# A change to a kernel

A Trainium2 kernel in raw Bass. Each change is traced through the code before it is run; then its result is given, and at the end why.

## The inputs

From the reference program:

~~~python
kernel_name = 'mk_metaformer_d1_conv_nchw2048_r4_f9501d'
_drawn_inputs = setup_inputs
def setup_inputs(seed: int=0):
    np.random.seed(seed)
    _w = jnp.asarray
    def _rec_inputs():
        import jax
        import jax.numpy as jnp
        _gk = jax.random.key(seed)
        x = -0.0003929 + 0.9999 * jax.random.normal(jax.random.fold_in(_gk, 1), (4, 512, 16, 32), jnp.float32)
        return x
    x = _rec_inputs()
    def _L0_conv_setup():
        import jax, jax.numpy as jnp
        import numpy as np
        B, L, H, D = (4, 512, 16, 32)
        KERNEL_SIZES = (3, 7, 15)
        C = H * D
        def _causal_dwconv(x_flat, w):
            k = w.shape[-1]
            return jax.lax.conv_general_dilated(x_flat, w, window_strides=(1,), padding=[(k - 1, 0)], dimension_numbers=('NCH', 'OIH', 'NCH'), feature_group_count=x_flat.shape[1])
        key = jax.random.key(seed)
        k0, k1, k2, k3, k4 = jax.random.split(key, 5)
        x = jax.random.normal(k0, (B, L, H, D), dtype=jnp.float32)
        w3 = jax.random.normal(k1, (C, 1, 3), dtype=jnp.float32) * 0.02
        w7 = jax.random.normal(k2, (C, 1, 7), dtype=jnp.float32) * 0.02
        w15 = jax.random.normal(k3, (C, 1, 15), dtype=jnp.float32) * 0.02
        bound = 1.0 / np.sqrt(3 * D)
        w_mix = jax.random.uniform(k4, (D, 3 * D), dtype=jnp.float32, minval=-bound, maxval=bound)
        return {'x': x, 'w3': w3, 'w7': w7, 'w15': w15, 'w_mix': w_mix}
    _L0_conv_all = _L0_conv_setup()
    _L0_conv_in = {k: v for k, v in _L0_conv_all.items() if k in ('w3', 'w7', 'w15', 'w_mix')}
    del _L0_conv_all
    def _L0_ffn_setup():
        import jax, jax.numpy as jnp
        import numpy as np
        NUM_EXPERTS = 8
        TOP_K = 2
        FFN_DIM = 512
        HIDDEN_DIM = 1024
        key = jax.random.key(seed)
        k0, k1, k2, k3, k4 = jax.random.split(key, 5)
        scale = 0.02
        return {'hidden_states': jax.random.normal(k0, (2, 256, FFN_DIM), dtype=jnp.float32), 'gate_w': jax.random.normal(k1, (NUM_EXPERTS, FFN_DIM), dtype=jnp.float32) * scale, 'w1': jax.random.normal(k2, (NUM_EXPERTS, FFN_DIM, HIDDEN_DIM), dtype=jnp.float32) * scale, 'w2': jax.random.normal(k3, (NUM_EXPERTS, HIDDEN_DIM, FFN_DIM), dtype=jnp.float32) * scale, 'w3': jax.random.normal(k4, (NUM_EXPERTS, FFN_DIM, HIDDEN_DIM), dtype=jnp.float32) * scale}
    _L0_ffn_all = _L0_ffn_setup()
    _L0_ffn_in = {k: v for k, v in _L0_ffn_all.items() if k in ('gate_w', 'w1', 'w2', 'w3')}
    del _L0_ffn_all
    return {'x': x, 'L0_conv_w3': _L0_conv_in['w3'], 'L0_conv_w7': _L0_conv_in['w7'], 'L0_conv_w15': _L0_conv_in['w15'], 'L0_conv_w_mix': _L0_conv_in['w_mix'], 'L0_ffn_gate_w': _L0_ffn_in['gate_w'], 'L0_ffn_w1': _L0_ffn_in['w1'], 'L0_ffn_w2': _L0_ffn_in['w2'], 'L0_ffn_w3': _L0_ffn_in['w3']}
def setup_inputs(seed=0):
    import zlib
    import numpy as np
    out = dict(_drawn_inputs(seed))
    spreads = {}
    factors = {'L0_conv_w3': 4.47, 'L0_conv_w7': 3.127}
    for name, (base, spread) in spreads.items():
        noise = np.random.default_rng([zlib.crc32(name.encode()), seed]).standard_normal(out[name].shape)
        drawn = base * np.exp(spread * noise) if base else spread * noise
        out[name] = jnp.asarray(drawn.astype(out[name].dtype))
    for name, factor in factors.items():
        out[name] = (out[name] * factor).astype(out[name].dtype)
    return out
~~~

## The kernel

This version passes the check below. Parts that the changes do not touch are left out, as marked.

~~~python
from contextlib import ExitStack
import concourse.bass as bass
from concourse import mybir
F32 = mybir.dt.float32
F32R = mybir.dt.float32r
I32 = mybir.dt.int32
ALU = mybir.AluOpType
ACT = mybir.ActivationFunctionType
AX_X = mybir.AxisListType.X
P = 128
NB = 4
L = 512
NQ = L // P
D = 32
NBLK = 16
TAPS = (3, 7, 15)
NS = len(TAPS)
LAGS = tuple(NQ * -(-(k + NQ - 1) // NQ) for k in TAPS)
TAP_AT = tuple(NBLK * sum(LAGS[n + 1:]) for n in range(NS))
PAD = max(LAGS) // NQ - 1
WB = 3
WC = 2 * LAGS[1] * D + LAGS[2] * D
XB = 4
NT = NBLK
E = 8
TILES = NT * 2 + E - 1
SLOT_TILES = 2 * -(-(TILES + 2) // 2)
UNITS = 6
TOKENS = NT * P
EPS_C = 1e-6
EPS_T = 1e-5
LONG = 5
STEPS = NS * LONG + NBLK - LONG
ORDER = (0, 1, 5, 2, 6, 3, 7, 4) + tuple(range(8, NT))
BATCHES = ((0, 8), (8, 12), (12, NT))
KB = 1024
RAW = (0, 8 * KB)
W_AT = 16 * KB
XT_AT = W_AT + 128 * KB
F_AT = XT_AT + 32 * KB
K_AT = F_AT + 16 * KB
HI_SLOT = (0, 1, 2, 3, 4, 14)
LO_SLOT = (5, 6, 7, 8, 13, 15)
RAW_SLOT = (9, 10, 11, 12)
HALO = NB * (PAD + P) * 4
def last_step(p):
    return NS * p + NS - 1 if p < LONG else p + 2 * LONG
def post_step(n):
    p = ORDER[n]
    return NS * LONG + p if p < LONG else last_step(p) + 1
def posts(t):
    return [n for n in range(NT) if post_step(n) == t]
def ended(t):
    return [p for p in range(NBLK) if last_step(p) == t]
def parts(t):
    if t < NS * LONG:
        order, head = (2 - t % NS,), NBLK - 1 - t // NS
    else:
        order, head = range(NS), NBLK - 1 - (t - 2 * LONG)
    return [(*divmod(NS * head + j, NBLK), j) for j in order]
def moment_bank(n):
    return 7 if n < BATCHES[0][1] and n % 2 else 4
def logit_bank(n):
    return 6 if BATCHES[1][0] <= n < BATCHES[1][1] else 5
def columns(t):
    return sum(LAGS[n] * D for n, _, _ in parts(t))
def metaformer(nc, xt, taps_d, mix_d, gate_d, units, out):
    with ExitStack() as ctx:
        def at(name, byte, shape, dt=F32):
            with ExitStack() as s:
                if byte:
                    s.enter_context(nc.sbuf_tensor(f"under_{name}", [P, byte // 4], F32))
                return s.enter_context(nc.sbuf_tensor(name, shape, dt))
        def sem(name):
            return ctx.enter_context(nc.semaphore(name))
        xn_dram = nc.dram_tensor("xn_rows", [TOKENS, L], F32, kind="Internal").ap()
        rows_of = [out[P * n:P * n + P, :].rearrange("(b d) (q i) -> (d q) b i", b=NB, q=NQ) for n in range(NT)]
        xn_of = [xn_dram[P * n:P * n + P, :].rearrange("(b d) (q i) -> (d q) b i", b=NB, q=NQ) for n in range(NT)]
        xs_hi = at("xs_hi", W_AT, [P, NBLK, NB, PAD + P], F32R)
        xs_lo = at("xs_lo", W_AT + 40 * KB, [P, NBLK, NB, PAD + P], F32R)
        small_at = W_AT + NBLK * HALO
        taps = at("taps", small_at, [P, NBLK * sum(LAGS)])
        mixT = at("mixT", small_at + 2560, [P, NS, D])
        xs = [at(f"xs{n}", small_at + 2944 + 2 * KB * n, [P, NB, P]) for n in range(2)]
        wc_at = W_AT + 40 * KB + NBLK * HALO
        wc = [at(f"wc{n}", wc_at + 4 * WC * n, [P, WC]) for n in range(WB)]
        wc_hi = [at(f"wc_hi{n}", wc_at + 4 * WC * (WB + n), [P, WC], F32R) for n in range(WB)]
        wc_lo = [at(f"wc_lo{n}", wc_at + 4 * WC * (2 * WB + n), [P, WC], F32R) for n in range(WB)]
        xnT = [at(f"xnT{n}", wc_at + 12 * WC * WB + 2 * KB * n, [P, NQ, P]) for n in range(2)]
        w_raw = ([at(f"w_raw{k}", RAW[k], [P, 4, 512]) for k in range(2)]
                 + [at(f"w_raw{2 + k}", W_AT + 8 * KB * s, [P, 4, 512]) for k, s in enumerate(RAW_SLOT)])
        w_hi = [at(f"w_hi{k}", W_AT + 8 * KB * s, [P, 4, 512], F32R) for k, s in enumerate(HI_SLOT)]
        w_lo = [at(f"w_lo{k}", W_AT + 8 * KB * s, [P, 4, 512], F32R) for k, s in enumerate(LO_SLOT)]
        hot_gate = at("hot_gate", RAW[0], [P, 2 * NT, 2, SLOT_TILES], F32R)
        XT = [at(f"XT{r}", XT_AT + 2 * KB * r, [P, NB, P]) for r in range(NBLK)]
        row_hot = at("row_hot", XT_AT, [P, 2 * NT, P], F32R)
        hot = at("hot", XT_AT + 16 * KB, [P, 2 * NT, SLOT_TILES])
        hot_token = at("hot_token", XT_AT + 22016, [P, 2 * NT, SLOT_TILES], F32R)
        xg = at("xg", XT_AT + 28160, [P, NQ, P])
        y = at("y", XT_AT + 30208, [P, L])
        hT_hi = at("hT_hi", F_AT, [P, 2, 4, P], F32R)
        hT_lo = at("hT_lo", F_AT + 4 * KB, [P, 2, 4, P], F32R)
        xT_hi = at("xT_hi", F_AT + 8 * KB, [P, NQ, P], F32R)
        xT_lo = at("xT_lo", F_AT + 10 * KB, [P, NQ, P], F32R)
# ... lines 105 to 113 left out
        cursor = [K_AT]
        def keep(name, shape, dt=F32):
            size = 4
            for n in shape[1:]:
# ... lines 118 to 155 left out
        gate_lo = keep("gate_lo", [P, 2 * NT])
        bn6 = [keep(f"bn6_{n}", [P, NB, 6]) for n in range(4)]
        spread = [keep(f"spread{n}", [P, NB, NQ, 6]) for n in range(4)]
        mv = [keep(f"mv{n}", [P, NB, 2]) for n in range(6)]
        rs = [keep(f"rs{n}", [P, NB]) for n in range(6)]
        nb = [keep(f"nb{n}", [P, NB]) for n in range(6)]
        B = [ctx.enter_context(nc.psum_tensor(f"bank{n}", [P, 512], F32)) for n in range(8)]
        x_in = [sem(f"x_in{r}") for r in range(NBLK)]
        taps_in = [sem(f"taps_in{n}") for n in range(2)]
        mix_in, gate_in = sem("mix_in"), sem("gate_in")
        consts, pool_step, dve_step, mask_made = sem("consts"), sem("pool_step"), sem("dve_step"), sem("mask_made")
        pads = sem("pads")
        x_spread, x_hop, x_var, x_sd, x_scale = (sem("x_spread"), sem("x_hop"), sem("x_var"), sem("x_sd"),
                                                 sem("x_scale"))
        x_norm, x_hi_out, x_lo_out = sem("x_norm"), sem("x_hi_out"), sem("x_lo_out")
        wc_ready, wc_hi_out, wc_lo_out = sem("wc_ready"), sem("wc_hi_out"), sem("wc_lo_out")
        step_ps, resid = sem("step_ps"), sem("resid")
        t_spread, t_hop, t_var, t_sd, t_scale = (sem("t_spread"), sem("t_hop"), sem("t_var"), sem("t_sd"),
                                                 sem("t_scale"))
# ... lines 175 to 193 left out
        CONSTS = 8
        def high_half(eng, e, k):
            eng.wait_ge(raw_in[k], (e + 1) * 16)
            eng.activation(w_hi[k][:], w_raw[k][:], ACT.Copy).then_inc(hi_ready[k], 1)
        def low_half(eng, e, k):
            eng.wait_ge(hi_ready[k], e + 1)
            eng.tensor_tensor(w_lo[k][:], w_raw[k][:], w_hi[k][:], ALU.subtract).then_inc(lo_ready[k], 1)
        block = ctx.enter_context(nc.Block())
        @block.sync
        def _(sp):
            for r in range(NBLK):
                sp.dma_start(XT[r][:], xt[:, r, :, :]).then_inc(x_in[r], 16)
            def load_unit(e, k):
                sp.dma_start(w_raw[k][:], units[bass.ds(e, 1), k, :, :].rearrange("e p (c n) -> p (e c) n", c=4)
                             ).then_inc(raw_in[k], 16)
            for k in range(2):
                load_unit(0, k)
            def store_sum(p):
                sp.wait_ge(resid, p + 1)
                sp.dma_start(rows_of[ORDER.index(p)], XT[p][:]).then_inc(acc_st[p % 4], 16)
            for p in range(LONG - 1):
                store_sum(p)
            sp.dma_start(out[TOKENS:, :], XT[0][:].rearrange("p b i -> p (b i)")).then_inc(spare_st, 16)
            for t in range(NS * LONG, STEPS + 2):
                for p in ended(t - 1):
                    store_sum(p)
                for n in posts(t - 1):
                    sp.wait_ge(xn_ready, n + 1)
                    sp.dma_start(xn_of[n], xnb[n % XB][:]).then_inc(xn_st[n % XB], 16)
            sp.wait_ge(step_ps, STEPS)
            sp.wait_ge(wc_lo_out, STEPS)
            for k in range(2, UNITS):
                load_unit(0, k)
            sp.wait_ge(gate_ps, 1)
            with sp.Fori(1, E) as e:
                for k in range(UNITS):
                    sp.wait_ge(lo_ready[k], e)
                    load_unit(e, k)
            sp.wait_ge(tables_ready, 1)
            total = sp.value_load(all_tiles[0:1, 0:1], min_val=E, max_val=TILES)
            sp.wait_ge(y_st, total * 16)
            sp.sem_inc(all_added, 1)
        @block.gpsimd
        def _(pool):
            steps = [0]
            def then_next(ins):
                steps[0] += 1
                ins.then_inc(pool_step, 1)
                pool.wait_ge(pool_step, steps[0])
# ... lines 243 to 250 left out
            then_next(pool.affine_select(out=groups, in_=ones[:].rearrange("p (d q) -> p d q", q=NQ),
                                         compare_op=ALU.is_ge, fill=0.0, base=0,
                                         pattern=[[-NQ, D], [0, NQ]], channel_multiplier=1))
            pool.affine_select(out=groups, in_=groups, compare_op=ALU.is_ge, fill=0.0, base=NQ - 1,
                               pattern=[[NQ, D], [0, NQ]], channel_multiplier=-1).then_inc(consts, 1)
            def multiply_taps(t):
                if t >= WB:
                    pool.wait_ge(wc_lo_out, t - WB + 1)
                at_col = 0
                for n, blk, j in parts(t):
                    v, first = LAGS[n], TAP_AT[n] + LAGS[n] * blk
                    shape = [P, v // NQ, D, NQ]
                    ins = pool.tensor_tensor(
                        wc[t % WB][:, at_col:at_col + v * D].rearrange("p (a d q) -> p a d q", d=D, q=NQ),
                        taps[:, first:first + v].rearrange("p (a q) -> p a q", q=NQ).unsqueeze(2).broadcast_to(shape),
                        mixT[:, j, :].unsqueeze(1).unsqueeze(3).broadcast_to(shape), ALU.mult)
                    at_col += v * D
                ins.then_inc(wc_ready, 1)
            pool.wait_ge(taps_in[0], 16)
            pool.wait_ge(mix_in, 16)
            multiply_taps(0)
            pool.memset(xs_hi[:, :, :, 0:PAD].bitcast(F32), 0.0).then_inc(pads, 1)
            pool.memset(xs_lo[:, :, :, 0:PAD].bitcast(F32), 0.0).then_inc(pads, 1)
            multiply_taps(1)
            multiply_taps(2)
            pool.affine_select(out=below[:], in_=ones[:], compare_op=ALU.is_gt, fill=0.0, base=0,
# ... lines 277 to 286 left out
            def gather(index):
                pool.indirect_dma_start(
                    out=xg[:].rearrange("p q i -> p (q i)"), out_offset=None, in_=xn_dram,
                    in_offset=bass.IndirectOffsetOnAxis(ap=index, axis=0)).then_inc(xg_in, 16)
            def pool_tile(t, t1, t2, following):
                last = pool.value_load(tile_last[0:1, bass.ds(t, 1)], min_val=0, max_val=1)
                def next_expert(k):
                    with pool.If_ne(last.val, 0):
                        low_half(pool, following, k)
# ... lines 296 to 307 left out
                pool.indirect_dma_start(
                    out=out, out_offset=bass.IndirectOffsetOnAxis(ap=add_at[:, 0:1], axis=0),
                    in_=y[:], in_offset=None, compute_op=ALU.add).then_inc(y_st, 16)
            for n in range(XB):
                pool.wait_ge(xn_st[n], 16 * NT // XB)
            for n in range(4):
                pool.wait_ge(acc_st[n], 16 * NBLK // 4)
            pool.wait_ge(src_ready, 1)
            gather(src_i[:, 0:1])
# ... lines 317 to 323 left out
                live = pool.value_load(tile_expert[0:1, bass.ds(t, 1)], min_val=0, max_val=E)
                with pool.If_ne(live.val, 0):
                    pool_tile(t, pool.snap(t + 1), pool.snap(t + 2), live)
                    pool.nop()
        @block.scalar
        def _(act):
            split = TAP_AT[1]
            act.dma_start(taps[:, 0:split], taps_d[:, 0:split]).then_inc(taps_in[0], 16)
            act.dma_start(mixT[:], mix_d).then_inc(mix_in, 16)
            act.dma_start(taps[:, split:], taps_d[:, split:]).then_inc(taps_in[1], 16)
            act.dma_start(gateT[:], gate_d).then_inc(gate_in, 16)
            def wc_high(t):
                cols = slice(0, columns(t))
                act.wait_ge(wc_ready, t + 1)
                if t >= WB:
                    act.wait_ge(step_ps, t - WB + 1)
                act.activation(wc_hi[t % WB][:, cols], wc[t % WB][:, cols], ACT.Copy).then_inc(wc_hi_out, 1)
            def x_deviation(r):
                act.wait_ge(x_var, r + 1)
                act.wait_ge(consts, 1)
                act.activation(rs[4 + r % 2][:], mv[4 + r % 2][:, :, 1], ACT.Sqrt, bias=eps[:, 0:1], scale=1.0).then_inc(x_sd, 1)
            def x_normal(r):
                act.wait_ge(x_scale, r + 1)
                if r >= 2:
                    act.wait_ge(x_lo_out, r - 1)
                for b in range(NB):
                    ins = act.activation(xs[r % 2][:, b, :], XT[r][:, b, :], ACT.Identity,
                                         bias=nb[4 + r % 2][:, b:b + 1], scale=rs[4 + r % 2][:, b:b + 1])
                ins.then_inc(x_norm, 1)
                act.wait_ge(x_norm, r + 1)
                act.wait_ge(pads, 1)
                act.activation(xs_hi[:, r, :, PAD:], xs[r % 2][:], ACT.Copy).then_inc(x_hi_out, 1)
            def token_turned(n):
                act.wait_ge(xnT_ps, n + 1)
# ... lines 358 to 362 left out
            def deviation(n):
                act.wait_ge(t_var, n + 1)
                act.activation(rs[n % 4][:], mv[n % 4][:, :, 1], ACT.Sqrt, bias=eps[:, 1:2], scale=1.0).then_inc(t_sd, 1)
            def normal(n):
                act.wait_ge(t_scale, n + 1)
                if n >= XB:
                    act.wait_ge(xn_st[n % XB], 16 * (n // XB))
                    act.wait_ge(xnT_ps, n - XB + 1)
                for b in range(NB):
                    ins = act.activation(xnb[n % XB][:, b, :], XT[ORDER[n]][:, b, :], ACT.Identity,
                                         bias=nb[n % 4][:, b:b + 1], scale=rs[n % 4][:, b:b + 1])
                ins.then_inc(xn_ready, 1)
# ... lines 375 to 378 left out
            for t in range(STEPS + 3):
                if t + 1 < NBLK:
                    x_deviation(t + 1)
                    x_normal(t + 1)
                for n in posts(t - 2):
                    token_turned(n)
                for n in posts(t - 1):
                    deviation(n)
                for n in posts(t - 1):
                    normal(n)
                if t + 2 < STEPS:
                    wc_high(t + 2)
                for k, freed in ((0, 22), (1, 24)):
                    if t == freed + 1:
                        act.wait_ge(step_ps, freed)
                        high_half(act, 0, k)
            for k in range(2, UNITS):
                high_half(act, 0, k)
            act.wait_ge(ex_in, 1)
            act.activation(ex[:], ex[:], ACT.Exp).then_inc(ex_out, 1)
            act.wait_ge(xg_ps, 1)
            act.activation(xT_hi[:], B[6][:].rearrange("p (q i) -> p q i", i=P), ACT.Copy).then_inc(xT_hi_out, 1)
            def act_tile(t, following):
                last = act.value_load(tile_last[0:1, bass.ds(t, 1)], min_val=0, max_val=1)
                def next_expert(*ks):
                    with act.If_ne(last.val, 0):
                        for k in ks:
                            act.wait_ge(unit_done, t * UNITS + (k + 1))
                            high_half(act, following, k)
                def silu(j):
                    act.wait_ge(unit_done, t * UNITS + (2 * j + 1))
                    act.activation(h[:, j, :], B[2 * j][:], ACT.Silu).then_inc(silu_out, 1)
                def hi(j):
                    act.wait_ge(hT_ps, t * 2 + (j + 1))
                    act.activation(hT_hi[:, j, :, :], B[4 + j][:].rearrange("p (c n) -> p c n", n=P),
                                   ACT.Copy).then_inc(hT_hi_out, 1)
# ... lines 415 to 423 left out
                next_expert(3, 4)
                act.wait_ge(unit_done, t * UNITS + UNITS)
                if isinstance(t, int):
                    act.wait_ge(gate_ready, 1)
# ... lines 428 to 440 left out
        def _(pe):
            def x_moments(r):
                pe.wait_ge(x_spread, r + 1)
                pe.matmul(B[6 + r % 2][:, 0:NB * NQ * 6], sumq[:], spread[r % 2][:].rearrange("p b q s -> p (b q s)"),
                          start=True, stop=True).then_inc(x_hop, 1)
            def t_moments(n):
                pe.wait_ge(t_spread, n + 1)
                pe.matmul(B[moment_bank(n)][:, 0:NB * NQ * 6], sumq[:],
                          spread[2 + n % 2][:].rearrange("p b q s -> p (b q s)"),
                          start=True, stop=True).then_inc(t_hop, 1)
            def conv(t, between):
                pe.wait_ge(x_lo_out, min(t + 1, NBLK))
                pe.wait_ge(wc_lo_out, t + 1)
                p = t // NS if t < NS * LONG else t - 2 * LONG
                opens, closes = t >= NS * LONG or t % NS == 0, last_step(p) == t
                if opens and p >= 2:
                    pe.wait_ge(resid, p - 1)
                out_bank = B[p % 2][:].rearrange("p (b i) -> p b i", i=P)
                at_col = 0
                for m, (n, blk, _) in enumerate(parts(t)):
                    if m == 1:
                        between()
                    count, r = LAGS[n] // NQ, NBLK - 1 - blk
                    for a in range(count):
                        cols, at_x = slice(at_col, at_col + P), slice(PAD - a, PAD - a + P)
                        first = opens and m == 0 and a == 0
                        final = closes and m == len(parts(t)) - 1 and a == count - 1
                        pe.matmul(out_bank, wc_hi[t % WB][:, cols], xs_hi[:, r, :, at_x], start=first, stop=False)
                        pe.matmul(out_bank, wc_hi[t % WB][:, cols], xs_lo[:, r, :, at_x], start=False, stop=False)
                        ins = pe.matmul(out_bank, wc_lo[t % WB][:, cols], xs_hi[:, r, :, at_x], start=False, stop=final)
                        at_col += P
                ins.then_inc(step_ps, 1)
            def turn(n):
                pe.wait_ge(xn_ready, n + 1)
                if n >= 2:
                    pe.wait_ge(xnT_out, n - 1)
                for b in range(NB):
                    ins = pe.transpose(B[2 + n % 2][:, P * b:P * b + P], xnb[n % XB][:, b, :], ident[:])
                ins.then_inc(xnT_ps, 1)
            def logit(n):
# ... lines 481 to 484 left out
                ins.then_inc(logit_ps, 1)
            def count(g):
                pe.wait_ge(mask_ready, g + 1)
                first, stop = BATCHES[g]
# ... lines 489 to 497 left out
            for t in range(STEPS + 3):
                if t == NS * LONG:
                    pe.wait_ge(consts, CONSTS)
                    pe.wait_ge(gate_in, 16)
                if t + 2 < NBLK:
                    x_moments(t + 2)
                for n in posts(t - 3):
                    logit(n)
                for n in posts(t - 1):
                    t_moments(n)
                for g, (_, stop) in enumerate(BATCHES):
                    if t == post_step(stop - 1) + 4:
                        count(g)
                def turns():
                    for n in posts(t - 2):
                        turn(n)
                if t >= STEPS or len(parts(t)) == 1:
                    turns()
                if t < STEPS:
                    conv(t, turns)
            logit(NT - 1)
            count(len(BATCHES) - 1)
            for a in range(2 * NT):
                if a % NT == 0:
                    pe.wait_ge(slots_hot, a // NT + 1)
                ins = pe.matmul(B[7][:, 0:SLOT_TILES], row_hot[:, a, :], hot_token[:, a, :],
# ... lines 524 to 532 left out
            def turn_tokens(n):
                pe.wait_ge(xg_in, n * 16)
                for q in range(NQ):
                    ins = pe.transpose(B[6][:, P * q:P * q + P], xg[:, q, :], ident[:])
                ins.then_inc(xg_ps, 1)
            def product(bank, stat_hi, stat_lo, k, c, start, stop):
                hi, lo = w_hi[k][:, c, :], w_lo[k][:, c, :]
                pe.matmul(B[bank][:], stat_hi, hi, start=start, stop=False)
                pe.matmul(B[bank][:], stat_hi, lo, start=False, stop=False)
                return pe.matmul(B[bank][:], stat_lo, hi, start=False, stop=stop)
            def pe_tile(t, split):
                def up(k):
                    pe.wait_ge(lo_ready[k], split)
                    for c in range(4):
                        ins = product(k, xT_hi[:, c, :], xT_lo[:, c, :], k, c, c == 0, c == 3)
                    ins.then_inc(unit_done, 1)
                def turn_h(j):
                    pe.wait_ge(h_out, t * 2 + (j + 1))
                    for c in range(4):
                        ins = pe.transpose(B[4 + j][:, P * c:P * c + P], h[:, j, P * c:P * c + P], ident[:])
                    ins.then_inc(hT_ps, 1)
                def down(j, chunks):
                    for c in chunks:
                        ins = product(7, hT_hi[:, j, c, :], hT_lo[:, j, c, :], 4 + j, c,
                                      j == 0 and c == 0, j == 1 and c == 3)
                    return ins
# ... lines 559 to 585 left out
        def _(dve):
            steps = [0]
            def then_next(ins):
                steps[0] += 1
                ins.then_inc(dve_step, 1)
                dve.wait_ge(dve_step, steps[0])
            def spread_moments(rows, slot):
                for b in range(NB):
                    ins = dve.bn_stats(bn6[slot][:, b, :], rows[:, b, :])
# ... lines 595 to 598 left out
            def join_moments(bank, out_slot):
                for b in range(NB):
                    ins = dve.bn_aggr(mv[out_slot][:, b, :], B[bank][:, NQ * 6 * b:NQ * 6 * (b + 1)])
                return ins
            def scale_of(slot):
                then_next(dve.reciprocal(rs[slot][:], rs[slot][:]))
                return dve.scalar_tensor_tensor(out=nb[slot][:], in0=mv[slot][:, :, 0], scalar=-1.0, in1=rs[slot][:],
                                                op0=ALU.mult, op1=ALU.mult)
            def x_stats(r):
                dve.wait_ge(x_in[r], 16)
                if r >= 2:
                    dve.wait_ge(x_hop, r - 1)
                spread_moments(XT[r], r % 2).then_inc(x_spread, 1)
            def x_join(r):
                dve.wait_ge(x_hop, r + 1)
                join_moments(6 + r % 2, 4 + r % 2).then_inc(x_var, 1)
            def x_scales(r):
                dve.wait_ge(x_sd, r + 1)
                scale_of(4 + r % 2).then_inc(x_scale, 1)
            def x_low(r):
                dve.wait_ge(x_hi_out, r + 1)
                dve.wait_ge(pads, 2)
                dve.tensor_tensor(xs_lo[:, r, :, PAD:], xs[r % 2][:], xs_hi[:, r, :, PAD:], ALU.subtract).then_inc(x_lo_out, 1)
            def wc_low(t):
                cols = slice(0, columns(t))
                dve.wait_ge(wc_hi_out, t + 1)
                dve.tensor_tensor(wc_lo[t % WB][:, cols], wc[t % WB][:, cols], wc_hi[t % WB][:, cols],
                                  ALU.subtract).then_inc(wc_lo_out, 1)
            def add_conv(p):
                dve.wait_ge(step_ps, last_step(p) + 1)
                ins = dve.tensor_tensor(XT[p][:], B[p % 2][:].rearrange("p (b i) -> p b i", i=P), XT[p][:], ALU.add)
                ins.then_inc(resid, 1)
            def t_stats(n):
                dve.wait_ge(resid, ORDER[n] + 1)
                if n >= 2:
                    dve.wait_ge(t_hop, n - 1)
                spread_moments(XT[ORDER[n]], 2 + n % 2).then_inc(t_spread, 1)
            def t_join(n):
                dve.wait_ge(t_hop, n + 1)
                join_moments(moment_bank(n), n % 4).then_inc(t_var, 1)
            def t_scales(n):
                dve.wait_ge(t_sd, n + 1)
                scale_of(n % 4).then_inc(t_scale, 1)
# ... lines 642 to 649 left out
            def mask_batch(g):
                first, stop = BATCHES[g]
                tiles, n = slice(first, stop), stop - first
                lg, top = logits[:, tiles, :], top1[:, tiles]
                dve.wait_ge(logit_ps, stop)
                then_next(dve.tensor_copy(lg, B[logit_bank(first)][:, E * first:E * stop].rearrange("p (t e) -> p t e", e=E)))
                then_next(dve.tensor_reduce(top, lg, AX_X, ALU.max))
                then_next(pick_first(lg, top, masks[:, tiles, 0, :]))
                then_next(dve.scalar_tensor_tensor(out=rest[:, 0:n, :], in0=masks[:, tiles, 0, :], scalar=-3.0e38, in1=lg,
                                                   op0=ALU.mult, op1=ALU.add))
                then_next(dve.tensor_reduce(top2[:, 0:n], rest[:, 0:n, :], AX_X, ALU.max))
                pick_first(rest[:, 0:n, :], top2[:, 0:n], masks[:, tiles, 1, :]).then_inc(mask_ready, 1)
            def rank_batch(g):
                first, stop = BATCHES[g]
                tiles, pairs, n = slice(first, stop), slice(2 * first, 2 * stop), stop - first
                dve.wait_ge(count_ps, g + 1)
                then_next(dve.tensor_copy(counts[:, :, tiles, :], B[7][:, 0:2 * P].rearrange(
                    "p (v t e) -> p v t e", v=2, e=E)[:, :, tiles, :]))
                for m in range(first, stop):
                    then_next(dve.tensor_tensor(running[:, m + 1, :], running[:, m, :], counts[:, 1, m, :], ALU.add))
                then_next(dve.tensor_tensor(base[:, tiles, :], counts[:, 0, tiles, :], running[:, tiles, :], ALU.add))
                shape = [P, n, 2, E]
                then_next(dve.tensor_tensor(picked[:, tiles, :, :], masks[:, tiles, :, :],
                                            base[:, tiles, :].unsqueeze(2).broadcast_to(shape), ALU.mult))
                then_next(dve.tensor_reduce(rank[:, pairs], picked[:, tiles, :, :].rearrange("p t j e -> p (t j) e"),
                                            AX_X, ALU.add))
                then_next(dve.tensor_copy(rank_i[:, 2, pairs], rank[:, pairs]))
                dve.tensor_scalar(rank_i[:, 0, pairs], rank_i[:, 2, pairs], 7, None, ALU.arith_shift_right)
                then_next(dve.tensor_scalar(rank_i[:, 1, pairs], rank_i[:, 2, pairs], P - 1, None, ALU.bitwise_and))
                then_next(dve.tensor_copy(rank_f[:, :, pairs], rank_i[:, 0:2, pairs]))
            def hot_rows(g):
                first, stop = BATCHES[g]
                pairs, n = slice(2 * first, 2 * stop), 2 * (stop - first)
                for p in range(first // 2, stop // 2):
                    dve.wait_ge(acc_st[p % 4], 16 * (p // 4 + 1))
                dve.wait_ge(spare_st, 16)
                return dve.tensor_tensor(row_hot[:, pairs, :], iota[:].unsqueeze(1).broadcast_to([P, n, P]),
                                         rank_f[:, 1, pairs].unsqueeze(2).broadcast_to([P, n, P]), ALU.is_equal)
# ... lines 688 to 709 left out
            for t in range(NS * LONG, STEPS + 2):
# ... lines 711 to 716 left out
                for n in posts(t - 1):
                    t_scales(n)
                if t + 1 < STEPS:
                    wc_low(t + 1)
                for g, (_, stop) in enumerate(BATCHES[:-1]):
                    if t == post_step(stop - 1) + 3:
                        mask_batch(g)
                    if t == post_step(stop - 1) + 4:
                        rank_batch(g)
                        hot_rows(g)
                if t == 24:
                    low_half(dve, 0, 0)
            mask_batch(len(BATCHES) - 1)
            rank_batch(len(BATCHES) - 1)
            hot_rows(len(BATCHES) - 1)
            cnt = running[:, NT, :]
            then_next(dve.tensor_tensor(over[:], cnt.unsqueeze(2).broadcast_to([P, E, 16]),
                                        thresholds[:].unsqueeze(1).broadcast_to([P, E, 16]), ALU.is_gt))
            then_next(dve.tensor_reduce(ntile[:], over[:], AX_X, ALU.add))
            then_next(dve.tensor_scalar(ntile[:], ntile[:], 1.0, None, ALU.max))
            then_next(dve.tensor_tensor(upto[:], earlier[:], ntile[:].unsqueeze(1).broadcast_to([P, E, E]), ALU.mult))
            then_next(dve.tensor_reduce(start_t[:], upto[:], AX_X, ALU.add))
            then_next(dve.tensor_tensor(picked[:], masks[:], start_t[:].unsqueeze(1).unsqueeze(1)
                                        .broadcast_to([P, NT, 2, E]), ALU.mult))
            then_next(dve.tensor_reduce(tile_f[:], picked[:].rearrange("p t j e -> p (t j) e"), AX_X, ALU.add))
            then_next(dve.tensor_tensor(tile_f[:], tile_f[:], rank_f[:, 0, :], ALU.add))
            for p in range(8, NBLK):
                dve.wait_ge(acc_st[p % 4], 16 * (p // 4 + 1))
            for k in range(2):
                tiles, pairs = slice(8 * k, 8 * k + 8), slice(NT * k, NT * k + NT)
                shape = [P, NT, SLOT_TILES]
                then_next(dve.tensor_tensor(hot[:, pairs, :], iota[:, 0:SLOT_TILES].unsqueeze(1).broadcast_to(shape),
                                            tile_f[:, pairs].unsqueeze(2).broadcast_to(shape), ALU.is_equal))
                shape = [P, NT // 2, 2, SLOT_TILES]
                dve.tensor_tensor(hot_token[:, pairs, :].rearrange("p (t j) s -> p t j s", j=2),
                                  hot[:, pairs, :].rearrange("p (t j) s -> p t j s", j=2),
                                  tokid[:, tiles].unsqueeze(2).unsqueeze(3).broadcast_to(shape),
                                  ALU.mult).then_inc(slots_hot, 1)
            then_next(dve.tensor_tensor(end[:], start_t[:], ntile[:], ALU.add))
            then_next(dve.tensor_tensor(passed[0:1], iota[0:1, 0:SLOT_TILES].unsqueeze(2).broadcast_to([1, SLOT_TILES, E]),
                                        end[0:1, :].unsqueeze(1).broadcast_to([1, SLOT_TILES, E]), ALU.is_ge))
            expert, live, following = (te[0:1, k, :] for k in range(3))
            then_next(dve.tensor_reduce(expert, passed[0:1], AX_X, ALU.add))
            low_half(dve, 0, 1)
            dve.wait_ge(slot_ps, 1)
            dve.tensor_scalar(src_i[:], B[7][:, 0:SLOT_TILES], 1.0, 0.0, ALU.subtract, ALU.max).then_inc(src_ready, 1)
            dve.tensor_copy(number[:], B[7][:, 0:SLOT_TILES])
            dve.tensor_scalar(live, expert, float(E), None, ALU.is_lt)
            then_next(dve.tensor_scalar(following, expert, 1.0, None, ALU.add))
            dve.tensor_tensor(tile_expert[:], following[:, 0:TILES], live[:, 0:TILES], ALU.mult)
            dve.tensor_copy(all_tiles[:], end[0:1, E - 1:E])
            then_next(dve.tensor_scalar(expert, expert, float(E - 1), None, ALU.min))
            dve.tensor_tensor(tile_last[:], expert[:, 1:TILES + 1], expert[:, 0:TILES], ALU.subtract)
            then_next(dve.tensor_scalar(empty[:], number[:], 0.0, None, ALU.is_equal))
            then_next(dve.tensor_tensor(empty[:], empty[:], spare[:], ALU.mult))
            dve.scalar_tensor_tensor(out=dst_i[:], in0=number[:], scalar=-1.0, in1=empty[:],
                                     op0=ALU.add, op1=ALU.add).then_inc(tables_ready, 1)
            def xT_rest(n):
                dve.wait_ge(xT_hi_out, n)
                dve.tensor_tensor(xT_lo[:], B[6][:].rearrange("p (q i) -> p q i", i=P), xT_hi[:],
                                  ALU.subtract).then_inc(xT_lo_out, 1)
            dve.tensor_tensor(ex[:], logits[:],
                              top1[:].unsqueeze(2).broadcast_to([P, NT, E]), ALU.subtract).then_inc(ex_in, 1)
            total, rsum, psum2 = (soft[:, k, :] for k in range(3))
            dve.wait_ge(ex_out, 1)
# ... lines 782 to 798 left out
            def dve_tile(t, following):
                last = dve.value_load(tile_last[0:1, bass.ds(t, 1)], min_val=0, max_val=1)
                def next_expert(*ks):
                    with dve.If_ne(last.val, 0):
                        for k in ks:
                            low_half(dve, following, k)
                def gate_up(j):
                    dve.wait_ge(silu_out, t * 2 + (j + 1))
                    dve.wait_ge(unit_done, t * UNITS + (2 * j + 2))
                    dve.tensor_tensor(h[:, j, :], B[2 * j + 1][:], h[:, j, :], ALU.mult).then_inc(h_out, 1)
                def rest_of_hT(j):
                    dve.wait_ge(hT_hi_out, t * 2 + (j + 1))
                    dve.tensor_tensor(hT_lo[:, j, :, :], B[4 + j][:].rearrange("p (c n) -> p c n", n=P),
                                      hT_hi[:, j, :, :], ALU.subtract).then_inc(hT_lo_out, 1)
# ... lines 813 to 830 left out
def kernel(**inputs):
# ... lines 832 to 835 left out
    def unit(k):
        if k < 4:
            w = _np.asarray(inputs[("L0_ffn_w1", "L0_ffn_w3")[k % 2]])
            half = w[:, :, 512 * (k // 2):512 * (k // 2) + 512]
            return half.reshape(E, P, NQ * 512)
        half = _np.asarray(inputs["L0_ffn_w2"])[:, 512 * (k - 4):512 * (k - 4) + 512, :]
        return half.reshape(E, NQ, P, 512).transpose(0, 2, 1, 3).reshape(E, P, NQ * 512)
    def lagged(n, name):
        w, k = _np.asarray(inputs[name])[:, 0, :].reshape(NBLK, D, -1).transpose(1, 0, 2), TAPS[n]
        out = _np.zeros((D, NQ, NBLK, LAGS[n]), w.dtype)
        for p in range(NQ):
            out[:, p, :, p:p + k] = w[:, :, ::-1]
        return out.reshape(P, NBLK * LAGS[n])
    x = _np.asarray(inputs["x"])
    laid = {
        "x": x.reshape(NB, P, NQ, NBLK, D).transpose(4, 2, 3, 0, 1)[:, :, ::-1].reshape(P, NBLK, NB, P),
        "taps": _np.concatenate([lagged(n, f"L0_conv_w{TAPS[n]}") for n in (2, 1, 0)], axis=1),
        "mix": _np.repeat(_np.asarray(inputs["L0_conv_w_mix"]).reshape(D, NS, D).transpose(2, 1, 0), NQ, axis=0),
        "gate": _np.asarray(inputs["L0_ffn_gate_w"]).reshape(E, P, NQ).transpose(1, 2, 0),
        "units": _np.stack([unit(k) for k in range(UNITS)], axis=1),
    }
    nc = _bacc.Bacc("TRN2", target_bir_lowering=False, num_devices=1)
    arrays, args = {}, []
    for name, value in laid.items():
        a = _np.ascontiguousarray(value)
        arrays[f"in_{name}"] = a
        args.append(nc.dram_tensor(f"in_{name}", a.shape, _mybir.dt.from_np(a.dtype), kind="ExternalInput").ap())
    args.append(nc.dram_tensor("out_x", (TOKENS + P, L), F32, kind="ExternalOutput").ap())
    metaformer(nc, *args)
    r = _run(nc, [arrays], core_ids=[0])
    rows = r.results[0]["out_x"][:TOKENS].reshape(NT, NB, D, NQ, P)
    heads = _np.empty((NBLK, NB, D, NQ, P), rows.dtype)
    for n, p in enumerate(ORDER):
        heads[NBLK - 1 - p] = rows[n]
    return _np.ascontiguousarray(heads.transpose(1, 4, 3, 0, 2)).reshape(inputs["x"].shape)
~~~

## The check

Each version is built for the chip and then run in the instruction-level simulator with its race detector on. The run must end, and the outputs must be finite and agree with the reference within bounds. A version can fail by a data race, a semaphore race, a deadlock, NaN or inf, wrong values, a read of memory that it has not written, or a refusal by the build. The simulator fills memory that was never written with NaN and refuses most reads of bytes that still belong to an earlier tile.

## Change 1, to the kernel above

~~~diff
--- before.py
+++ after.py
@@ -19,7 +19,8 @@
 TAP_AT = tuple(NBLK * sum(LAGS[n + 1:]) for n in range(NS))
 PAD = max(LAGS) // NQ - 1
 WB = 3
-WC = 2 * LAGS[1] * D + LAGS[2] * D
+WC = 2 * (LAGS[1] - NQ) * D + NQ * D + LAGS[2] * D
+ZB = 3
 XB = 4
 NT = NBLK
 E = 8
@@ -39,10 +40,10 @@
 XT_AT = W_AT + 128 * KB
 F_AT = XT_AT + 32 * KB
 K_AT = F_AT + 16 * KB
-HI_SLOT = (0, 1, 2, 3, 4, 14)
-LO_SLOT = (5, 6, 7, 8, 13, 15)
+HI_SLOT = (0, 2, 4, 6, 8, 14)
+LO_SLOT = (1, 3, 5, 7, 13, 15)
 RAW_SLOT = (9, 10, 11, 12)
-HALO = NB * (PAD + P) * 4
+HALO = 2 * NB * (PAD + P) * 4
 def last_step(p):
     return NS * p + NS - 1 if p < LONG else p + 2 * LONG
 def post_step(n):
@@ -52,19 +53,29 @@
     return [n for n in range(NT) if post_step(n) == t]
 def ended(t):
     return [p for p in range(NBLK) if last_step(p) == t]
-def parts(t):
-    if t < NS * LONG:
-        order, head = (2 - t % NS,), NBLK - 1 - t // NS
-    else:
-        order, head = range(NS), NBLK - 1 - (t - 2 * LONG)
-    return [(*divmod(NS * head + j, NBLK), j) for j in order]
 def moment_bank(n):
     return 7 if n < BATCHES[0][1] and n % 2 else 4
 def logit_bank(n):
     return 6 if BATCHES[1][0] <= n < BATCHES[1][1] else 5
+def head_parts(h):
+    return [(*divmod(NS * h + j, NBLK), j) for j in range(NS)]
+def pair(h):
+    p = head_parts(h)
+    return (p[2], p[1]) if p[2][0] == p[1][0] else (p[1], p[0])
+def chunks(t):
+    h = NBLK - 1 - (t // NS if t < NS * LONG else t - 2 * LONG)
+    two = pair(h)
+    single = [p for p in head_parts(h) if p not in two]
+    each = two + tuple(single)
+    runs = [(n, blk, j, LAGS[n] // NQ - (1 if (n, blk, j) in two else 0)) for n, blk, j in each]
+    if t < NS * LONG:
+        runs = [runs[t % NS]]
+    if t >= NS * LONG or t % NS == NS - 1:
+        runs.append((two[0][0], None, 1 if two[0][2] == 1 else 0, 1))
+    return runs
 def columns(t):
-    return sum(LAGS[n] * D for n, _, _ in parts(t))
-def metaformer(nc, xt, taps_d, mix_d, gate_d, units, out):
+    return sum(count * P for _, _, _, count in chunks(t))
+def metaformer(nc, xt, taps_d, mix_d, joint_d, gate_d, units, out):
     with ExitStack() as ctx:
         def at(name, byte, shape, dt=F32):
             with ExitStack() as s:
@@ -76,13 +87,15 @@
         xn_dram = nc.dram_tensor("xn_rows", [TOKENS, L], F32, kind="Internal").ap()
         rows_of = [out[P * n:P * n + P, :].rearrange("(b d) (q i) -> (d q) b i", b=NB, q=NQ) for n in range(NT)]
         xn_of = [xn_dram[P * n:P * n + P, :].rearrange("(b d) (q i) -> (d q) b i", b=NB, q=NQ) for n in range(NT)]
-        xs_hi = at("xs_hi", W_AT, [P, NBLK, NB, PAD + P], F32R)
-        xs_lo = at("xs_lo", W_AT + 40 * KB, [P, NBLK, NB, PAD + P], F32R)
+        xs_parts = at("xs_parts", W_AT, [P, NBLK, 2, NB, PAD + P], F32R)
+        xs_hi, xs_lo = xs_parts[:, :, 0, :, :], xs_parts[:, :, 1, :, :]
+        joint = [at(f"joint{n}", RAW[0] + 4 * KB * n, [P, 2, NB, P], F32R) for n in range(ZB)]
+        joint_w = at("joint_w", RAW[0] + 12 * KB, [P, NBLK * NQ + 2 * D])
         small_at = W_AT + NBLK * HALO
         taps = at("taps", small_at, [P, NBLK * sum(LAGS)])
         mixT = at("mixT", small_at + 2560, [P, NS, D])
         xs = [at(f"xs{n}", small_at + 2944 + 2 * KB * n, [P, NB, P]) for n in range(2)]
-        wc_at = W_AT + 40 * KB + NBLK * HALO
+        wc_at = W_AT + 73 * KB
         wc = [at(f"wc{n}", wc_at + 4 * WC * n, [P, WC]) for n in range(WB)]
         wc_hi = [at(f"wc_hi{n}", wc_at + 4 * WC * (WB + n), [P, WC], F32R) for n in range(WB)]
         wc_lo = [at(f"wc_lo{n}", wc_at + 4 * WC * (2 * WB + n), [P, WC], F32R) for n in range(WB)]
@@ -162,6 +175,8 @@
         B = [ctx.enter_context(nc.psum_tensor(f"bank{n}", [P, 512], F32)) for n in range(8)]
         x_in = [sem(f"x_in{r}") for r in range(NBLK)]
         taps_in = [sem(f"taps_in{n}") for n in range(2)]
+        joint_in = sem("joint_in")
+        joint_st = [sem(f"joint_st{n}") for n in range(ZB)]
         mix_in, gate_in = sem("mix_in"), sem("gate_in")
         consts, pool_step, dve_step, mask_made = sem("consts"), sem("pool_step"), sem("dve_step"), sem("mask_made")
         pads = sem("pads")
@@ -206,15 +221,31 @@
             def load_unit(e, k):
                 sp.dma_start(w_raw[k][:], units[bass.ds(e, 1), k, :, :].rearrange("e p (c n) -> p (e c) n", c=4)
                              ).then_inc(raw_in[k], 16)
-            for k in range(2):
-                load_unit(0, k)
+            def join_halves(p):
+                blocks = [NBLK - 1 - blk for _, blk, _ in pair(NBLK - 1 - p)]
+                last = LAGS[pair(NBLK - 1 - p)[0][0]] // NQ - 1
+                sp.wait_ge(x_lo_out, max(blocks) + 1)
+                if p >= ZB:
+                    sp.wait_ge(step_ps, last_step(p - ZB) + 1)
+                for m, r in enumerate(blocks):
+                    for half in range(2):
+                        rows = slice(2 * D * m + D * half, 2 * D * m + D * half + D)
+                        sp.dma_start(joint[p % ZB][rows].bitcast(F32),
+                                     xs_parts[2 + half::NQ, r, :, :, PAD - last:PAD - last + P].bitcast(F32)
+                                     ).then_inc(joint_st[p % ZB], 16)
             def store_sum(p):
                 sp.wait_ge(resid, p + 1)
                 sp.dma_start(rows_of[ORDER.index(p)], XT[p][:]).then_inc(acc_st[p % 4], 16)
+            join_halves(0)
+            join_halves(1)
             for p in range(LONG - 1):
                 store_sum(p)
+                if p + 2 < LONG + 1:
+                    join_halves(p + 2)
             sp.dma_start(out[TOKENS:, :], XT[0][:].rearrange("p b i -> p (b i)")).then_inc(spare_st, 16)
             for t in range(NS * LONG, STEPS + 2):
+                if t - 2 * LONG + 1 < NBLK:
+                    join_halves(t - 2 * LONG + 1)
                 for p in ended(t - 1):
                     store_sum(p)
                 for n in posts(t - 1):
@@ -222,7 +253,7 @@
                     sp.dma_start(xn_of[n], xnb[n % XB][:]).then_inc(xn_st[n % XB], 16)
             sp.wait_ge(step_ps, STEPS)
             sp.wait_ge(wc_lo_out, STEPS)
-            for k in range(2, UNITS):
+            for k in range(UNITS):
                 load_unit(0, k)
             sp.wait_ge(gate_ps, 1)
             with sp.Fori(1, E) as e:
@@ -257,14 +288,19 @@
                 if t >= WB:
                     pool.wait_ge(wc_lo_out, t - WB + 1)
                 at_col = 0
-                for n, blk, j in parts(t):
-                    v, first = LAGS[n], TAP_AT[n] + LAGS[n] * blk
-                    shape = [P, v // NQ, D, NQ]
+                head = NBLK - 1 - (t // NS if t < NS * LONG else t - 2 * LONG)
+                for n, blk, j, count in chunks(t):
+                    first, shape = TAP_AT[n] + LAGS[n] * (blk or 0), [P, count, D, NQ]
+                    lags, mixing = taps[:, first:first + count * NQ], mixT[:, j, :]
+                    if blk is None:
+                        pool.wait_ge(joint_in, 16)
+                        lags = joint_w[:, NQ * head:NQ * head + NQ]
+                        mixing = joint_w[:, NBLK * NQ + D * j:NBLK * NQ + D * j + D]
                     ins = pool.tensor_tensor(
-                        wc[t % WB][:, at_col:at_col + v * D].rearrange("p (a d q) -> p a d q", d=D, q=NQ),
-                        taps[:, first:first + v].rearrange("p (a q) -> p a q", q=NQ).unsqueeze(2).broadcast_to(shape),
-                        mixT[:, j, :].unsqueeze(1).unsqueeze(3).broadcast_to(shape), ALU.mult)
-                    at_col += v * D
+                        wc[t % WB][:, at_col:at_col + count * P].rearrange("p (a d q) -> p a d q", d=D, q=NQ),
+                        lags.rearrange("p (a q) -> p a q", q=NQ).unsqueeze(2).broadcast_to(shape),
+                        mixing.unsqueeze(1).unsqueeze(3).broadcast_to(shape), ALU.mult)
+                    at_col += count * P
                 ins.then_inc(wc_ready, 1)
             pool.wait_ge(taps_in[0], 16)
             pool.wait_ge(mix_in, 16)
@@ -330,6 +366,7 @@
             split = TAP_AT[1]
             act.dma_start(taps[:, 0:split], taps_d[:, 0:split]).then_inc(taps_in[0], 16)
             act.dma_start(mixT[:], mix_d).then_inc(mix_in, 16)
+            act.dma_start(joint_w[:], joint_d).then_inc(joint_in, 16)
             act.dma_start(taps[:, split:], taps_d[:, split:]).then_inc(taps_in[1], 16)
             act.dma_start(gateT[:], gate_d).then_inc(gate_in, 16)
             def wc_high(t):
@@ -388,11 +425,7 @@
                     normal(n)
                 if t + 2 < STEPS:
                     wc_high(t + 2)
-                for k, freed in ((0, 22), (1, 24)):
-                    if t == freed + 1:
-                        act.wait_ge(step_ps, freed)
-                        high_half(act, 0, k)
-            for k in range(2, UNITS):
+            for k in range(UNITS):
                 high_half(act, 0, k)
             act.wait_ge(ex_in, 1)
             act.activation(ex[:], ex[:], ACT.Exp).then_inc(ex_out, 1)
@@ -457,17 +490,21 @@
                     pe.wait_ge(resid, p - 1)
                 out_bank = B[p % 2][:].rearrange("p (b i) -> p b i", i=P)
                 at_col = 0
-                for m, (n, blk, _) in enumerate(parts(t)):
-                    if m == 1:
+                runs = chunks(t)
+                for m, (n, blk, _, count) in enumerate(runs):
+                    if m == 1 and t >= NS * LONG:
                         between()
-                    count, r = LAGS[n] // NQ, NBLK - 1 - blk
+                    if blk is None:
+                        pe.wait_ge(joint_st[p % ZB], 64 * (p // ZB + 1))
                     for a in range(count):
                         cols, at_x = slice(at_col, at_col + P), slice(PAD - a, PAD - a + P)
+                        hi, lo = ((joint[p % ZB][:, 0, :, :], joint[p % ZB][:, 1, :, :]) if blk is None else
+                                  (xs_hi[:, NBLK - 1 - blk, :, at_x], xs_lo[:, NBLK - 1 - blk, :, at_x]))
                         first = opens and m == 0 and a == 0
-                        final = closes and m == len(parts(t)) - 1 and a == count - 1
-                        pe.matmul(out_bank, wc_hi[t % WB][:, cols], xs_hi[:, r, :, at_x], start=first, stop=False)
-                        pe.matmul(out_bank, wc_hi[t % WB][:, cols], xs_lo[:, r, :, at_x], start=False, stop=False)
-                        ins = pe.matmul(out_bank, wc_lo[t % WB][:, cols], xs_hi[:, r, :, at_x], start=False, stop=final)
+                        final = closes and m == len(runs) - 1 and a == count - 1
+                        pe.matmul(out_bank, wc_hi[t % WB][:, cols], hi, start=first, stop=False)
+                        pe.matmul(out_bank, wc_hi[t % WB][:, cols], lo, start=False, stop=False)
+                        ins = pe.matmul(out_bank, wc_lo[t % WB][:, cols], hi, start=False, stop=final)
                         at_col += P
                 ins.then_inc(step_ps, 1)
             def turn(n):
@@ -511,7 +548,7 @@
                 def turns():
                     for n in posts(t - 2):
                         turn(n)
-                if t >= STEPS or len(parts(t)) == 1:
+                if t >= STEPS or t < NS * LONG:
                     turns()
                 if t < STEPS:
                     conv(t, turns)
@@ -724,8 +761,6 @@
                     if t == post_step(stop - 1) + 4:
                         rank_batch(g)
                         hot_rows(g)
-                if t == 24:
-                    low_half(dve, 0, 0)
             mask_batch(len(BATCHES) - 1)
             rank_batch(len(BATCHES) - 1)
             hot_rows(len(BATCHES) - 1)
@@ -757,7 +792,8 @@
                                         end[0:1, :].unsqueeze(1).broadcast_to([1, SLOT_TILES, E]), ALU.is_ge))
             expert, live, following = (te[0:1, k, :] for k in range(3))
             then_next(dve.tensor_reduce(expert, passed[0:1], AX_X, ALU.add))
-            low_half(dve, 0, 1)
+            for k in range(2):
+                low_half(dve, 0, k)
             dve.wait_ge(slot_ps, 1)
             dve.tensor_scalar(src_i[:], B[7][:, 0:SLOT_TILES], 1.0, 0.0, ALU.subtract, ALU.max).then_inc(src_ready, 1)
             dve.tensor_copy(number[:], B[7][:, 0:SLOT_TILES])
@@ -846,11 +882,31 @@
         for p in range(NQ):
             out[:, p, :, p:p + k] = w[:, :, ::-1]
         return out.reshape(P, NBLK * LAGS[n])
+    def halves():
+        out = _np.zeros((P, NBLK * NQ + 2 * D), _np.asarray(inputs["x"]).dtype)
+        mix = _np.asarray(inputs["L0_conv_w_mix"]).reshape(D, NS, D)
+        for h in range(NBLK):
+            for m, (n, blk, j) in enumerate(pair(h)):
+                k = TAPS[n]
+                w = _np.asarray(inputs[f"L0_conv_w{k}"])[blk * D:blk * D + D, 0, ::-1]
+                for half in range(2):
+                    rows = slice(2 * D * m + D * half, 2 * D * m + D * half + D)
+                    for q in range(NQ):
+                        v = LAGS[n] - NQ + q - 2 - half
+                        if 0 <= v < k:
+                            out[rows, NQ * h + q] = w[:, v]
+        for which, js in enumerate(((2, 1), (1, 0))):
+            for m, j in enumerate(js):
+                for half in range(2):
+                    rows = slice(2 * D * m + D * half, 2 * D * m + D * half + D)
+                    out[rows, NBLK * NQ + D * which:NBLK * NQ + D * which + D] = mix[:, j, :].T
+        return out
     x = _np.asarray(inputs["x"])
     laid = {
         "x": x.reshape(NB, P, NQ, NBLK, D).transpose(4, 2, 3, 0, 1)[:, :, ::-1].reshape(P, NBLK, NB, P),
         "taps": _np.concatenate([lagged(n, f"L0_conv_w{TAPS[n]}") for n in (2, 1, 0)], axis=1),
         "mix": _np.repeat(_np.asarray(inputs["L0_conv_w_mix"]).reshape(D, NS, D).transpose(2, 1, 0), NQ, axis=0),
+        "joint": halves(),
         "gate": _np.asarray(inputs["L0_ffn_gate_w"]).reshape(E, P, NQ).transpose(1, 2, 0),
         "units": _np.stack([unit(k) for k in range(UNITS)], axis=1),
     }
~~~

### Trace

1. The diff, in order.
 - WC shrinks and ZB = 3 appears. HI_SLOT and LO_SLOT are re-dealt. HALO doubles.
 - `parts` is replaced by `head_parts`, `pair` and `chunks`; `metaformer` gains `joint_d`.
 - xs_hi and xs_lo become views of `xs_parts`; `joint[0..2]` and `joint_w` lie at RAW[0]; wc_at is now written as `W_AT + 73 * KB`.
 - Semaphores `joint_in` and `joint_st[3]` are added.
 - SP: `join_halves` is added; the early loads of units 0 and 1 are postponed.
 - Pool: `multiply_taps` handles joint chunks. ACT: loads joint_w, loses its early high halves.
 - PE: `conv` takes joint operands. DVE: low halves 0 and 1 move later. Host: `halves()`.

2. Space. LAGS = (8, 12, 20), PAD = 4.
 - xs_parts takes 16·4224 = 67584 bytes. Then come taps 2560, mixT 384 and xs 4096, ending at 74624, below wc_at = 73 KB = 74752.
 - WC = 2·8·32 + 128 + 640 = 1280, so nine buffers take 46080 bytes, to 120832 (118 KB); xnT runs to 122 KB, below 128 KB.
 - joint fills 0–12 KB and joint_w takes 512 bytes from 12 KB, inside the 16 KB of RAW. All fit.

3. Columns. Head 10 (t = 15) has n = 1, 1 paired and n = 2 single: 2 + 2 + 5 + 1 = 10 chunks, 1280 columns, exactly WC. Head 9 has 2 + 2 + 3 + 1 = 8. Early steps reach at most 5 + 1 = 6. No count is 0: n = 0 gives 2 − 1 = 1. No overrun.

4. Is it right to keep only half of the last chunk's partitions? `out[:, p, :, p:p + k]` is nonzero at v = LAGS−4+qo when v − p < k. For all three lengths that means p > 1 + qo, so only q = 2 and 3 count. `xs_parts[2 + half::NQ, ...]` takes those partitions, and the tap index `LAGS[n] - NQ + q - 2 - half` equals v − p. Columns `PAD - last` equal the shift a = LAGS/4 − 1 of the chunk removed. The algebra holds.

5. Do the pairs agree? A pair must share n. h = 5: parts 15, 16, 17, so (17, 16), n = 1. h = 10: 30, 31, 32, so (31, 30), n = 1. Other heads are uniform. `1 if two[0][2] == 1 else 0` picks mix block (2,1) or (1,0), in the order `halves` writes. Rows 64m + 32·half match on host and DMA; mix[:, j, :].T matches mixT's (in, out). Early order is p2, p1, p0, as `2 - t % NS` gave. The arguments follow `laid`: x, taps, mix, joint, gate, units. Values agree.

6. Is the join's source written before it is read? For p = 0, `last` = 4, so columns 0..3, the pads, are read too. SP waits `x_lo_out` ≥ max(blocks)+1; DVE signals that only after `x_hi_out` and `pads` ≥ 2. Thus both memsets, the high half and the low half precede it. The largest case, head 5, has r = 14, 15 and waits for 16.

7. Join semaphores. Four DMAs per p give 64, and PE waits `64 * (p // ZB + 1)`, a full count. Round two on a slot is issued only after `step_ps` ≥ last_step(p−3)+1, which follows PE's wait and its reads. The Trainium skill's warning on DMAs sharing a semaphore concerns partial counts; here every one of the four must finish for 64. No ambiguity and no overwrite.

8. Can SP's in-order queue deadlock?
 - join 2 follows resid 1, which needs step 2, which needs join 0, already issued.
 - join 4 follows resid 3 (step 8, join 2) and needs x_lo_out 14, less than conv(14) needs.
 - join 5 follows resid 4 (step 11, join 3). join 6 at t = 15 waits for step_ps 12.
 - Steady state: conv(t) needs join(t−10), issued at SP iteration t−1 after iteration t−2 has waited for resid of step t−3 and xn_ready of posts(t−3). The resid needs conv(t−3); xn_ready needs PE's t_moments at iteration t−2, before conv(t−2), and, through ACT's `token_turned`, the turn inside conv(t−2).
 - The join's own wait needs conv(t−3).
 - join 15 is issued at t = 24, before conv(25).
 Some of DVE's early loop is left out, but no printed join waits on a later conv than its own.

9. Postponed weights. `load_unit(0, 0..1)` overwrites joint and joint_w. SP has waited `step_ps` 26 (all joint matmuls) and `wc_lo_out` 26 (behind wc_ready, so Pool's last joint_w read). ACT's halves then wait raw_in, so xs_parts, taps and wc are dead by transitivity. ACT's removed `step_ps` waits 22 and 24 are covered by that. DVE's low halves wait hi_ready and come before its slot_ps wait. hot_gate shares RAW; its writer is left out, but both DVE reads are now ahead of the same slot_ps wait as unit 1's was.

10. Does slot 14 (112–120 KB), now covering xnT0 (118–120 KB), get overwritten too soon? ACT writes w_hi[5] there, while PE's logit(14) reads xnT0. On PE, iteration t = 28 runs logit(14), then turn(15). ACT's `token_turned(15)` waits `xnT_ps` ≥ 16 in its t = 28 pass, ahead of high_half(0, 5). The Trainium skill states that matmuls complete in program order, so logit(14) is over by then. Slot 15 covers xnT1; it is a low-half slot, and DVE waits `logit_ps` 16 in the last mask_batch. If the left-out line for unit 5's first low half is on DVE, that covers it.

11. Operand legality. The join is a plain DMA on SP, F32 to F32 after bitcast, with no cast. Its source steps four partitions in dim 0, and later dims stay within a row; the DMA rule forbids later dims stepping partitions, and none does here. Blocks of 2 × 4 merge as stride 132 and runs are 512 bytes. Matmul operands `joint[...][:, 0, :, :]` start at partition 0 and are contiguous. F32R tiles filled through an F32 view already occur with the pad memsets, and the bytes here are copies of already rounded values. A builder check on DMA-fed F32R is the one open point; the Trainium skill does not say.

12. PE grouping. `first` is set at m = 0, a = 0; `final` falls on the joint chunk, since closes holds exactly where it is appended. `between` at m = 1 is limited to t ≥ 15, and turns() covers the rest, so none is doubled or lost.

13. Weighing. No fault was found. The riskiest new access is w_hi[5] over xnT0, closed by `act.wait_ge(xnT_ps, n + 1)` at n = 15; next is the join's read of xs_parts, closed by `sp.wait_ge(x_lo_out, max(blocks) + 1)`. The version is expected to pass, with the unseen lines and the F32R feed as remaining risk.

Verdict before the run: it passes the check (chance of passing: 80 in 100).

### Result

The version passed the check. It also gave the right result on a Trainium2 chip.

## Why change 1 passed

A near version deadlocked:

~~~text
DeadlockException: Deadlock detected!
simulate(): machine quiescent with 35 timeline(s) still parked — deadlock:
  core 0 I-1884: parked on SemWait { wait: SyncWait { sync_type: semaphore, id: 158, ant_name: Some("xnT_out"), wait_mode: sem_ge_imm, wait_value: Some(12), wait_reg: None }, receive_overhead_ns: 29 }
  core 0 I-215: parked on SemWait { wait: SyncWait { sync_type: semaphore, id: 147, ant_name: Some("xn_ready"), wait_mode: sem_ge_imm, wait_value: Some(13), wait_reg: None }, receive_overhead_ns: 0 }
[cut]
~~~

From that version to this one:

~~~diff
--- before.py
+++ after.py
@@ -426,9 +426,5 @@
                 if t + 2 < STEPS:
                     wc_high(t + 2)
-                for k, freed in ((0, 22), (1, 24)):
-                    if t == freed + 1:
-                        act.wait_ge(step_ps, freed)
-                        high_half(act, 0, k)
-            for k in range(2, UNITS):
+            for k in range(UNITS):
                 high_half(act, 0, k)
             act.wait_ge(ex_in, 1)
@@ -766,6 +762,4 @@
                         rank_batch(g)
                         hot_rows(g)
-                if t == 24:
-                    low_half(dve, 0, 0)
             mask_batch(len(BATCHES) - 1)
             rank_batch(len(BATCHES) - 1)
@@ -799,5 +793,6 @@
             expert, live, following = (te[0:1, k, :] for k in range(3))
             then_next(dve.tensor_reduce(expert, passed[0:1], AX_X, ALU.add))
-            low_half(dve, 0, 1)
+            for k in range(2):
+                low_half(dve, 0, k)
             dve.wait_ge(slot_ps, 1)
             dve.tensor_scalar(src_i[:], B[7][:, 0:SLOT_TILES], 1.0, 0.0, ALU.subtract, ALU.max).then_inc(src_ready, 1)
~~~

The change moves `load_unit(0, 0)` and `load_unit(0, 1)` on SP from the start to after `sp.wait_ge(step_ps, STEPS)`, because `joint` and `joint_w` now occupy RAW. A consumer of those loads that stands in an engine's loop ahead of work that SP waits for would then wait for ever.

The near version kept `high_half(act, 0, 0)` in ACT's pass t = 23. It waits `raw_in[0]` ≥ 16. SP cannot load until it leaves its loop, where iteration t = 24 waits `xn_ready` ≥ 13 for n = 12. `normal(12)` runs in ACT's pass t = 24. ACT and SP wait on each other.

The message fits. The wait for `xn_ready` 13 is likely SP's. The wait for `xnT_out` 12 is likely PE's `logit(11)` at t = 25, whose wait is left out: `token_turned(11)` also lies in pass 24. ACT's own wait is not among the printed lines; it would be in the cut part.

In this version `for k in range(UNITS):` stands after ACT's loop, and `low_half(dve, 0, 0)` after DVE's. DVE's old place at t = 24 would also have closed a cycle: it waits `hi_ready[0]`, while ACT's loop still needs later `t_scale` (not run alone).

In the kernel before the change, SP issued both loads before the convolution, which protected the early halves. The rule, that a queued wait blocks everything behind it, comes from the code and the message.

The trace in hindsight. The forecast was right, but the place that could most easily have broken was not tested. Step 9 came nearest: it checked the postponed loads against overwriting only. Step 8 followed SP's queue without asking what in ACT's loop waits on `raw_in`, and step 13 ranked other accesses as riskiest.

One step has false words. Step 1: "low halves 0 and 1 move later"; only unit 0's moves, while unit 1's stays after the reduce into `expert`.

The recounted space, columns, tap algebra, join counts and step numbers hold. Steps 8, 9 and 10 touch left-out lines: DVE's early loop, the `hot_gate` writer, the xnT indexing and unit 5's low half. The result settles step 11's doubt about a builder check on DMA-fed F32R operands, and the chip run separately gave the right result.

To carry over. When a change postpones a load on one queue, find every wait for that load on the other engines and check that none stands ahead of work that the loading queue must see finished before it issues the load.
